# A change to a kernel

A Trainium2 kernel in raw Bass. Each change is traced through the code before it is run; then its result is given, and at the end why.

## The inputs

From the reference program:

~~~python
kernel_name = 'mk_gnn_resnorm_d2_gnn_r8_c1e341'
~~~

The reference program's inputs, by name, type and shape:

~~~text
x: float32 [6250, 256]
src: int32 [106250]
dst: int32 [106250]
edge_type_16: int32 [106250]
L0_gnn_relvectors: float32 [16, 256]
L0_gnn_w_ih: float32 [768, 256]
L0_gnn_w_hh: float32 [768, 256]
L0_gnn_b_ih: float32 [768]
L0_gnn_b_hh: float32 [768]
L1_gnn_W: float32 [256, 256]
~~~

## The kernel

This version passes the check below. Parts that the changes do not touch are left out, as marked.

~~~python
from contextlib import ExitStack
import concourse.bass as bass
from concourse import mybir
F32, BF16, F16, I32 = mybir.dt.float32, mybir.dt.bfloat16, mybir.dt.float16, mybir.dt.int32
ALU, ACT = mybir.AluOpType, mybir.ActivationFunctionType
AX_X = mybir.AxisListType.X
N, D, E, R = 6250, 256, 106250, 16
P = 128
NT = -(-N // P)
LAST = N - (NT - 1) * P
B = NT + 1
C = 832
# ... lines 13 to 17 left out
H = 8
NG = C // H
J = NG + NT - 1
S = 4
SC = 2 * H
KC = -(-C // P)
KROWS = [min(P, C - k * P) for k in range(KC)]
W0 = D + R
RS = W0 + R
FG = 7
U = 4
# ... lines 29 to 32 left out
CH = 4
G = C // CH
# ... lines 35 to 51 stand in the diff
W8 = 2 * U
COUNTING = 41
CLOSE = FIRST + COUNTING
PLACE = CLOSE + 2
PLAN = PLACE + 1
PERMUTE = PLACE + 8
BATCHES = (WIN - PERMUTE) // 2
SPLIT_LAG = 5
QUAD = SUB // CH * 4
LAST_ROOTS = ((44, 2), (46, 2), (48, 1))
LAST_NODES = {44: (40,), 45: (41,), 46: (42,), 47: (43, 44), 48: (45,), 49: (46, 47, 48)}
# ... lines 63 to 69 stand in the diff
class Count:
    def __init__(self, sem):
# ... lines 72 to 78 left out
        self.first, self.per = self.value(), per
# ... lines 80 to 83 left out
def build(nc, x, src, dst, etype, rel, w_ih, w_hh, b_ih, b_hh, w1, out, table0, gdram, xpd):
    ctx = ExitStack()
    with ctx:
        def sb(name, shape, dt=F32):
            return ctx.enter_context(nc.sbuf_tensor(name, shape, dt))
        def sem(name):
            return ctx.enter_context(nc.semaphore(name))
        ps = ctx.enter_context(nc.psum_tensor("ps", [P, 8, 512], F32))
        iota = sb("iota", [P, IO])
        iota_p = sb("iota_p", [P, CH])
        ones_16 = sb("ones_16", [P, P], F16)
        ident = sb("ident", [P, P])
        ones = sb("ones", [P, P])
        zero_bf = sb("zero_bf", [P, P], BF16)
        sums1 = sb("sums1", [P, B * D])
        taken = [0]
        def early(*shape, dt=F32):
# ... lines 101 to 103 left out
            words = size * (4 if dt in (F32, I32) else 2) // 4
            part = sums1[:, taken[0]:taken[0] + words]
            taken[0] += words
            assert taken[0] <= NT * D
            part = part if dt == F32 else part.bitcast(dt)
            if len(shape) == 2:
                part = part.rearrange("p (a b) -> p a b", a=shape[0])
            if len(shape) == 3:
                part = part.rearrange("p (a b c) -> p a b c", a=shape[0], b=shape[1])
# ... lines 113 to 123 left out
        begin_b = taken[0]
# ... lines 125 to 128 left out
        before = early(P)
# ... lines 130 to 134 left out
        def again(first, last):
            at = [first]
            def part(*shape, dt=F32):
                size = 1
                for d in shape:
                    size *= d
                words = size * (4 if dt in (F32, I32) else 2) // 4
                view = sums1[:, at[0]:at[0] + words]
                at[0] += words
                assert at[0] <= last, (at[0], last)
                view = view if dt == F32 else view.bitcast(dt)
                if len(shape) == 2:
                    view = view.rearrange("p (a b) -> p a b", a=shape[0])
                if len(shape) == 3:
                    view = view.rearrange("p (a b c) -> p a b c", a=shape[0], b=shape[1])
                return view
            return part
        wnat = again(end_a - 2 * C, end_a)(2 * G3 // P // 2, D), again(begin_b, begin_b + SUB * P)(2 * G3 // P // 2 + 2, D)
        first = again(begin_b + SUB * P, end_b)
# ... lines 154 to 158 left out
        wide = again(end_a, end_a + KC * P)(KC, P)
        second = again(0, 3 * C)
        degc = second(2, SUB // 2 * B)
        tot = second(CH, SUB // CH, B)
        base1 = second(CH, SUB // CH, B)
        third = again(3 * C, 4 * C)
# ... lines 165 to 176 stand in the diff
        def perm_set(hots, buckets):
            return hots(PB, P, dt=F16), buckets(PB, G, dt=F16), hots(PB, P, dt=F16), hots(PB, P, dt=F16)
        free = again(begin_b, begin_b + SUB * P)
# ... lines 180 to 184 left out
        beside = again(end_a, end_b)
# ... lines 186 to 189 left out
        beside = again(begin_b, end_b)
        gate = beside(2, 2 * D)
        yc, g_out, tA = beside(U, D), beside(2, D), beside(2, D)
        beside = again(end_b, end_b + 2 * W0 + D)
# ... lines 194 to 199 left out
        m16 = sb("m16", [P, C], F16)
        n16 = sb("n16", [P, C], F16)
# ... lines 202 to 205 left out
        col1 = sb("col1", [P, 3, CH])
        upto1 = sb("upto1", [P, CH])
# ... lines 208 to 213 stand in the diff
        plain = KC * P
        dst_c, next_c, src_c, typ_c = (
            rows[:, a * plain:(a + 1) * plain].bitcast(I32).rearrange("p (k s) -> p k s", k=KC) for a in range(4))
        chunk = rows[:, 4 * plain:6 * plain].rearrange("p (k s w) -> p k s w", k=KC, w=2)
        pay0 = rows[:, 6 * plain:6 * plain + 2 * C].rearrange("p (c w) -> p c w", w=2)
# ... lines 219 to 230 stand in the diff
        onehot = sb("onehot", [P, U, H, P])
        sums0 = sb("sums0", [P, B * W0])
        planes = onehot[:, :, :, :].rearrange("p u k v -> p (u k v)")
# ... lines 234 to 241 left out
        def late(*shape, dt=F32):
# ... lines 243 to 245 left out
            words = size * (4 if dt in (F32, I32) else 2) // 4
# ... lines 247 to 253 left out
        perm1 = perm_buffers(late)
        scratch1 = late(2 * G)
# ... lines 256 to 276 left out
        s_slot = [sem(f"s_slot_{k}") for k in range(SC)]
        s_deg_oh, s_deg_mm, s_own = sem("s_deg_oh"), sem("s_deg_mm"), per_layer("s_own")
        s_before, s_degc, s_tot, s_seen = sem("s_before"), sem("s_degc"), sem("s_tot"), sem("s_seen")
        s_o2, s_run, s_prod, s_part = sem("s_o2"), sem("s_run"), sem("s_prod"), sem("s_part")
        s_pm, s_pv, s_pp, s_ext = sem("s_pm"), sem("s_pv"), sem("s_pp"), sem("s_ext")
        s_node_rd = sem("s_node_rd")
        s_marks, s_marks_mm = sem("s_marks"), sem("s_marks_mm")
        s_grp, s_free = map(per_layer, ("s_grp", "s_free"))
        s_upto, s_upto_mm = sem("s_upto"), sem("s_upto_mm")
        s_chunk, s_past, s_plan_mm, s_plan_rd = sem("s_chunk"), sem("s_past"), sem("s_plan_mm"), sem("s_plan_rd")
        s_exp = sem("s_exp")
        s_rows = [sem(f"s_rows{k}") for k in range(S * H)]
        s_ids, s_oh, s_mm, s_acc = map(per_layer, ("s_ids", "s_oh", "s_mm", "s_acc"))
# ... lines 290 to 296 left out
        s_y, s_ve, s_yc, s_ct, s_ycT = (sem(n) for n in ("s_y", "s_ve", "s_yc", "s_ct", "s_ycT"))
        s_whole = sem("s_whole")
# ... lines 299 to 304 stand in the diff
            return t // U if t < LAST_ROOTS[0][0] else next(
                LAST_ROOTS[0][0] // U + k for k, (a, n) in enumerate(LAST_ROOTS) if a <= t < a + n)
# ... lines 307 to 314 left out
        def whole_chunks(engine, t, a, first, done):
            engine.dma_start(t[:, 0:KC - 1, :], a[first:first + (KC - 1) * P * P].rearrange("(k p s) -> p k s", p=P, s=P)
                             ).then_inc(done, 16)
        def last_chunk(engine, t, a, first, done):
            r, at = FULL - (KC - 1) * P, (KC - 1) * P * P + first
            engine.dma_start(t[0:r, KC - 1, :], a[at:at + r * P].rearrange("(p s) -> p s", s=P)).then_inc(done, 16)
            engine.dma_start(t[r:r + 1, KC - 1, 0:REST - first], a[FULL * P + first:E].rearrange("(p s) -> p s", p=1)
                             ).then_inc(done, 16)
        block = ctx.enter_context(nc.Block())
        @block.sync
        def _(sp):
            whole_chunks(sp, dst_c, dst, 0, s_dst_in)
            whole_chunks(sp, next_c, dst, 1, s_dst_in)
            sp.wait_ge(s_pad, 4)
            last_chunk(sp, dst_c, dst, 0, s_dst_in)
            last_chunk(sp, next_c, dst, 1, s_dst_in)
            for a, w in enumerate((w_ih, w_hh)):
                sp.dma_start(wnat[a][:, 0:G3 // P], w.rearrange("(k p) d -> p k d", p=P)).then_inc(s_w, 16)
            sp.dma_start(wnat[1][:, G3 // P:G3 // P + 2], w1.rearrange("(k p) d -> p k d", p=P)).then_inc(s_w, 16)
            sp.dma_start(rel_s[:, :], rel).then_inc(s_w, 16)
            for a, b in enumerate((b_ih, b_hh)):
                sp.dma_start(brow[a], b.rearrange("(a n) -> a n", a=1)).then_inc(s_w, 16)
# ... lines 337 to 341 left out
            def arrived(n, i, s, h):
                for k in range(h):
                    sp.wait_ge(s_rows[s * h + k], i * 16 + (n * NG // S * 16 + 16))
                sp.sem_inc(s_grp[n], 1)
            def groups(n, table, count, ring, h, steps):
                arrived(n, 0, 0, h)
                arrived(n, 0, 1, h)
                sp.wait_ge(s_plan_rd, n + 1)
                for i in range(count // ring - 1):
                    for s in range(ring):
                        done = sp.value_load(table[0:1, bass.ds(i * ring + s, 1)], min_val=1, max_val=steps)
                        sp.wait_ge(s_mm[n], done)
                        sp.sem_inc(s_free[n], 1)
                        arrived(n, i + (s + 2) // ring, (s + 2) % ring, h)
                for s in range(2, ring):
                    arrived(n, count // ring - 1, s, h)
# ... lines 358 to 362 left out
            sp.wait_ge(s_pp, NB + 2)
            for k in range(2):
                sp.wait_ge(s_gst[k], (OWN_A + 1 - k) // 2 * 16)
            own_rows(0, OWN_A // 2, P)
            own_rows(OWN_A // 2, OWN_A - OWN_A // 2, P)
            for k in range(2):
                sp.wait_ge(s_gst[k], (NT + 1 - k) // 2 * 16)
            sp.wait_ge(s_x1, NT)
            sp.wait_ge(s_sums0, 2)
# ... lines 372 to 378 stand in the diff
                             ).then_inc(s_ost, 16)
            for a, tiles in PUTS:
                sp.wait_ge(s_o, a + tiles)
                put(a, tiles, P)
            sp.wait_ge(s_od, NT - ROOTS[-1])
            put(ROOTS[-1], NT - 1 - ROOTS[-1], P)
            put(NT - 1, 1, LAST)
            sp.wait_ge(s_ost, (len(PUTS) + 2) * 16)
        @block.gpsimd
        def _(pool):
# ... lines 389 to 391 left out
            Q.memset(tidx[:, C:C + S * H], 0).then_inc(s_ones, 1)
            Q.memset(ones[:, :], 1.0).then_inc(s_ones, 1)
# ... lines 394 to 484 left out
        def _(dve):
# ... lines 486 to 488 left out
            def note(ins):
                order[0].add(ins)
            def settle():
                dve.wait_ge(order[0].sem, order[0].value())
            def step(ins):
                note(ins)
                settle()
# ... lines 496 to 499 left out
            def floor_of(out_ap, in_ap, unit):
                rounded(out_ap, in_ap, -(unit - 1) / 2, 1.0 / unit)
# ... lines 502 to 604 left out
            def one_hot(out_ap, keys, count, width):
                return V.tensor_tensor(
                    out_ap, ps[:, 6, 0:width].rearrange("p (a v) -> p a v", a=1).to_broadcast([P, count, width]),
                    keys.rearrange("p (k a) -> p k a", a=1).to_broadcast([P, count, width]), ALU.is_equal)
            def hots(j, h, tiles, load=None):
# ... lines 610 to 616 left out
                dest = dve.value_load(steps_v[0][0:1, bass.ds(j * 5 + 4, 1)], min_val=0,
                                      max_val=((S - 1) * H) * RS + W0)
# ... lines 619 to 630 left out
            def evict(j, h, at):
                dve.wait_ge(s_mm[0], j + 1)
                dve.wait_ge(s_acc[0], j + 2)
                dest = sums0[:, bass.ds(at, W0)]
                V.tensor_tensor(dest, dest, ps[:, h, 0:W0], ALU.add).then_inc(s_acc[0], 1)
            def walk(first, last, task=None):
                if first == 0:
                    dve.sem_inc(s_acc[0], 2)
                    for j in range(2):
                        hots(j, j, tiles_of(j))
                tiles = tiles_of(first + 2)
                for j in range(first, last):
                    if task:
                        task(j)
                    at = hots(j + 2, (j + 2) % U, tiles, lambda: sums_at(j))
                    if j < last - 1:
# ... lines 647 to 691 stand in the diff
                V.scalar_tensor_tensor(xp[:, k, 2 * D:G3], ps[:, 2, 0:D], 0.5, bias[:, 3 * D:4 * D],
                                       ALU.mult, ALU.add).then_inc(s_xpv, 1)
# ... lines 694 to 738 left out
            def places(r, h):
# ... lines 740 to 744 left out
                dve.wait_ge(s_part, r * (SUB // 2) + SUB // 2)
                V.tensor_tensor(prod, hots, ps[:, 4:6, 0:SUB // 2 * B], ALU.mult).then_inc(s_prod, 1)
# ... lines 747 to 751 left out
            def split_places(k):
# ... lines 753 to 755 left out
                dve.wait_ge(s_part, (k * 4 + 5) * (SUB // 2))
# ... lines 757 to 759 left out
                step(V.scalar_tensor_tensor(cells(m16[:, :]), cells(n16[:, :]), -float(P), cells(pos),
                                            ALU.mult, ALU.add))
            def chunk_columns():
# ... lines 763 to 772 stand in the diff
                    note(V.tensor_tensor_scan(cum[:, g, :], g1[:, g, :], z1[:, g, :], 0.0, ALU.add, ALU.add))
                settle()
                step(V.tensor_tensor(off, g1, cum, ALU.subtract))
# ... lines 776 to 778 left out
                diagonal = ident[0:NT, 0:NT].rearrange("p (a b) -> p a b", a=1).to_broadcast([NT, CH, NT])
                for c, r in enumerate((cum, dif, e1)):
# ... lines 781 to 787 stand in the diff
                floor_of(n_end[0:NT, :], col1[0:NT, 2, :], P)
                step(V.scalar_tensor_tensor(m_end[0:NT, :], n_end[0:NT, :], -float(P), col1[0:NT, 2, :],
                                            ALU.mult, ALU.add))
                for g in range(CH):
# ... lines 792 to 819 stand in the diff
                dve.wait_ge(s_pp, q + 1)
# ... lines 821 to 835 stand in the diff
                    dve.wait_ge(s_marks_mm, g)
                note(V.tensor_scalar(marks_n[0:NT, 0, :], iota[0:NT, 0:G], n_end[0:NT, g:g + 1], None, ALU.is_gt))
                note(V.tensor_scalar(marks_n[0:NT, 1, :], iota[0:NT, 0:G], n_end[0:NT, g:g + 1], None, ALU.is_equal))
                step(V.tensor_scalar(marks_m[0:NT, :], iota[0:NT, 0:P], m_end[0:NT, g:g + 1], None, ALU.is_ge))
                dve.sem_inc(s_marks, 1)
            def extract(g, scratch):
                part = slice(g * G, (g + 1) * G)
                hb, lo = scratch[:, 0:G], scratch[:, G:2 * G]
                dve.wait_ge(s_pp, (g + 1) * NB + 2)
                dve.wait_ge(s_marks_mm, g + 1)
                bank = 2 if g else 0
                step(V.tensor_scalar(hb, ps[:, 7, G:2 * G], -(P - 1) / 2, 1.0 / P, ALU.add, ALU.mult))
                step(V.tensor_scalar(hb, hb, MAGIC, None, ALU.add))
                step(V.tensor_scalar(hb, hb, MAGIC, None, ALU.subtract))
                step(V.scalar_tensor_tensor(lo, hb, -float(P), ps[:, 7, G:2 * G], ALU.mult, ALU.add))
                note(V.scalar_tensor_tensor(tkey[:, part], ps[:, bank, 0:G], float(P), lo, ALU.mult, ALU.add))
                step(V.scalar_tensor_tensor(hb, ps[:, 7, 0:G], 8.0, hb, ALU.mult, ALU.add))
                step(V.tensor_copy(tidx[:, part], hb))
                dve.sem_inc(s_ext, 1)
                dve.sem_inc(s_tix, G // (S1 * H1))
# ... lines 856 to 884 left out
            def node_beside(t, u, tiles, now=None, more=True):
                j = t + WIN
                at = hots(j + 2, (u + 2) % U, tiles, lambda: sums_at(j))
                tiles = tiles_of(j + 3) if more else None
# ... lines 889 to 899 left out
            def whole(t):
                dve.wait_ge(s_h, t + 1)
                part = sums1[:, t * D:(t + 1) * D]
                V.scalar_tensor_tensor(part, ps[:, (5, 7)[t % 2], 0:D], deg_rs[:, t:t + 1], sums0[:, t * W0:t * W0 + D],
                                       ALU.mult, ALU.add).then_inc(s_whole, 1)
            def spread(t, u):
                dve.wait_ge(s_whole, t + 1)
                dve.sem_inc(s_vgo, 1)
                note(V.bn_stats(st_all[:, u, :], sums1[:, bass.ds(t * D, D)]))
            def moments(u):
                settle()
                dve.sem_inc(s_vgo, 1)
                note(V.bn_aggr(mv_all[:, u, :], st_all[:, u, :]))
            def collect(t, tiles):
                settle()
                note(V.tensor_scalar(ve_all[:, bass.ds(t, tiles)], mv_all[:, 0:tiles, 1], EPS, None, ALU.add))
                note(V.tensor_scalar(mean_all[:, bass.ds(t, tiles)], mv_all[:, 0:tiles, 0], -1.0, None, ALU.mult))
            def final_roots(a, z):
                part = slice(a, z)
                settle()
                step(V.tensor_scalar(half_all[:, part], ve_all[:, part], -0.5, None, ALU.mult))
                roots(rs_all[:, part], ve_all[:, part], half_all[:, part], sq_all[:, part], root_all[:, part], ALU.add)
                step(V.tensor_tensor(mean_all[:, part], mean_all[:, part], rs_all[:, part], ALU.mult))
                dve.sem_inc(s_shift, 1)
            V.memset(zero_bf[:, :], 0.0).then_inc(s_zero, 1)
# ... lines 925 to 936 stand in the diff
            step(V.tensor_tensor(wide, dst_c, next_c, ALU.is_gt))
            step(V.reduce_sum(flag[:, 0:1], wide.rearrange("p k s -> p (k s)"), axis=AX_X))
# ... lines 939 to 1006 left out
            def placing_step(j):
# ... lines 1008 to 1014 left out
                if j == PLAN + 1:
                    degree_roots()
                if j == PLAN + 2:
                    plan_nodes()
                if j == PLAN + 4:
                    plan_groups()
                if j == PLAN + 6:
                    plan_releases()
                    dve.sem_inc(s_pp, 2)
                if r >= SPLIT_LAG and (r - SPLIT_LAG) % 4 == 0 and r < SPLIT_LAG + RND:
                    split_places((r - SPLIT_LAG) // 4)
                if j == WIN - 2:
# ... lines 1027 to 1038 left out
            dve.wait_ge(s_pp, BATCHES + 2)
            gates(0, 0)
            tiles = tiles_of(WIN + 2)
            for u in range(U):
                tiles = node_beside(u, u, tiles, BATCHES + u if u < 2 else None, u < U - 1)
            for i in range(4):
                tiles = tiles_of(i * W8 + (WIN + U + 2))
                for u in range(W8):
                    tiles = node_beside(i * W8 + (U + u), u, tiles, None, u < W8 - 1)
            tiles = tiles_of(WIN + U + 4 * W8 + 2)
            for u in range(2 * U):
                tiles = node_beside(U + 4 * W8 + u, u, tiles, None, u < 2 * U - 1)
            for t in range(J - WIN, NT):
# ... lines 1052 to 1055 left out
                if t == J - WIN:
                    dve.wait_ge(s_acc[0], J + 2)
                    extract(0, ttyp.bitcast(F32))
                for first, tiles in LAST_ROOTS:
                    if first + tiles - 1 == t:
                        node_roots(first, first % U, tiles)
            settle()
            step(V.memset(sums1[:, (NT - 1) * D:B * D], 0.0))
# ... lines 1064 to 1091 stand in the diff
                moments(t % U)
                if t == NT - 2:
# ... lines 1094 to 1096 left out
            for t in range(ROOTS[-1], NT):
                part = sums1[:, t * D:(t + 1) * D]
# ... lines 1099 to 1101 left out
        def _(act):
# ... lines 1103 to 1113 left out
            for w, (dest, bank) in enumerate(((tkey, 6), (ttyp, 2))):
                act.wait_ge(s_exp, w + 2)
                for c, (a, z) in enumerate(((0, 512), (512, C))):
                    A.copy(dest[:, a:z], ps[:, bank + c, 0:z - a]).then_inc(s_keys, 1)
            at = 0
            for dest in weight_tiles():
                act.wait_ge(s_wtr, at + 1)
                A.copy(dest, ps[:, TURN[at % len(TURN)], 0:P]).then_inc(s_wcp, 1)
# ... lines 1122 to 1289 left out
        def _(pe):
# ... lines 1291 to 1316 left out
            def count(ready, done):
                pe.wait_ge(ready, 1)
                M.matmul(ps[:, 2, 0:B], ones[:, :], counts[:, 0, :], start=True, stop=True)
                M.matmul(ps[:, 3, 0:B], before, counts[:, 0, :], start=True, stop=True).then_inc(done, 1)
# ... lines 1321 to 1325 left out
            def expand():
# ... lines 1327 to 1338 left out
                M.matmul(ps[:, 0, 0:B], ones[0:B, :], rowset[0:B, 7, :], start=False, stop=True).then_inc(s_cuts_mm, 1)
            def plan():
                pe.wait_ge(s_past, 1)
                pe.wait_ge(s_keys, 4)
                M.matmul(ps[:, 2, 0:J], ones[0:NT, :], past[0:NT, :], start=True, stop=True)
                M.matmul(ps[:, 3, 0:J], colrep[0:NT, :], past[0:NT, :], start=True, stop=True).then_inc(s_plan_mm, 1)
# ... lines 1345 to 1358 stand in the diff
                prod.then_inc(s_mm[n], 1)
            def walk(first, last, beside=None):
                for j in range(first, last):
# ... lines 1362 to 1373 stand in the diff
                                    start=start and a == 0, stop=not start and a + P >= width)
                return last
# ... lines 1376 to 1411 left out
            def x_unit(j):
                t = (j - FIRST) // 2
                if (j - FIRST) % 2 == 0 and t < NT:
                    hidden(t)
                elif (j - FIRST) % 2 and t + 1 < NT:
# ... lines 1417 to 1428 stand in the diff
                pe.wait_ge(s_upto, 2)
                for g in range(CH):
                    last = M.matmul(ps[64:65, 7, g * NG1:(g + 1) * NG1], upto1[0:NG1, g:g + 1], ident[0:NG1, 0:NG1],
                                    start=True, stop=True)
                last.then_inc(s_upto_mm, 1)
            def counting_step(j):
# ... lines 1435 to 1437 left out
                if j == CLOSE - 1:
                    clear(4, SUB // 2 * B, False)
                    clear(5, SUB // 2 * B, False).then_inc(s_deg_mm, 1)
# ... lines 1441 to 1450 left out
            def placing_step(j):
# ... lines 1452 to 1454 left out
                if j == PLAN:
                    plan_nodes()
                if j == PLAN + 2:
                    plan_groups()
                if j == PLAN + 4:
                    plan_releases()
                if j == PLAN + 6:
                    pe.wait_ge(s_plan_rd, 2)
                    begin_chunk(0)
                x_unit(j)
                if j >= PERMUTE + 2 and (j - PERMUTE) % 2 == 0:
                    q = (j - PERMUTE) // 2 - 1
                    pe.wait_ge(s_pm, q * 2 + 2)
                    batch(q, set_of(q))
            def batch(at, slot):
                pe.wait_ge(s_pv, at * (2 * PB) + 2 * PB)
                for k in range(PB):
                    for w in range(2):
                        last = M.matmul(ps[:, 7, w * G:(w + 1) * G], slot[2 + w][:, k, :], slot[1][:, k, :],
                                        start=False, stop=False)
                last.then_inc(s_pp, 1)
            def begin_chunk(g):
                if g:
                    pe.wait_ge(s_ext, g)
# ... lines 1479 to 1486 left out
            def counts_over(t, k):
# ... lines 1488 to 1490 left out
                M.transpose(ps[0:R, 2, D:D + P], red[:, k, D:W0], ident[:, :]).then_inc(s_cn, 1)
# ... lines 1492 to 1500 left out
            def inputs(t):
# ... lines 1502 to 1506 left out
                for c in range(2):
                    last = M.matmul(ps[:, 4, 0:D], redT[:, c * P:c * P + P], wT[:, 0, c, 2 * D:G3],
# ... lines 1509 to 1515 stand in the diff
                last.then_inc(s_ct, 1)
            def second(t):
                pe.wait_ge(s_ycT, t + 1)
                if t > 1:
                    pe.wait_ge(s_whole, t - 1)
                for c in range(2):
                    last = M.matmul(ps[:, (5, 7)[t % 2], 0:D], sT[:, t % 2, c * P:c * P + P], w1T[:, c, :],
                                    start=(c == 0), stop=(c == 1))
                last.then_inc(s_h, 1)
            def node_beside(t, u, now=None):
# ... lines 1526 to 1529 left out
                if now is not None:
                    pe.wait_ge(s_pm, now * 2 + 2)
# ... lines 1532 to 1557 left out
            pe.wait_ge(s_acc[0], J + 2)
            marks(0)
            for t in range(J - WIN, NT):
                if t < NT - 2:
                    counts_over(t + 2, t % 2)
                if t < NT - 1:
# ... lines 1564 to 1598 stand in the diff
    import numpy as _np
    import concourse.bacc as _bacc
# ... lines 1601 to 1615 left out
~~~

## The check

Each version is built for the chip and then run in the instruction-level simulator with its race detector on. The run must end, and the outputs must be finite and agree with the reference within bounds. A version can fail by a data race, a semaphore race, a deadlock, NaN or inf, wrong values, a read of memory that it has not written, or a refusal by the build. The simulator fills memory that was never written with NaN and refuses most reads of bytes that still belong to an earlier tile.

## Change 1, to the kernel above

~~~diff
--- before.py
+++ after.py
@@ -35,17 +35,28 @@
 H1 = 4
 S1 = 4
 NG1 = G // H1
-J1 = NG1 + NT - 1
+STEP1 = (2, 2, 2, 4)
+LONG = 3
+NH = tuple(G // h for h in STEP1)
+JH = tuple(n + NT - 1 for n in NH)
+AT1 = tuple(sum(JH[:g]) for g in range(CH + 1))
+J1 = AT1[CH]
+JL = AT1[LONG]
 SUB = 16
 RND = C // SUB
 PB = 8
 NB = G // PB
 LOOPED = NB // U * U
-THIRDS = NB // U
+SPOTS = tuple(q * 9 // 2 for q in range(NB))
+BATCH_LAG = 5
+MARK = SPOTS[-1] + 4
+EXTRACT = SPOTS[-1] + 12
+OWN_STEPS = 16
 ROOTS = (16, 32, 44)
 PUTS = ((0, 7), (7, 7), (14, 7), (21, 7), (28, 7), (35, 9))
 BANKS1 = (0, 1, 3, 4)
-IO = max(J, G)
+REST_AT = 512 - JH[LONG]
+IO = max(J, G, max(JH))
 WIN = NG + U
 OWN_A = 19
 OWN_B = 1 + -(-(NT - 1 - OWN_A) // FG)
@@ -63,7 +74,7 @@
 GUESS = 0x5f3759df
 MAGIC = 1.5 * 2.0 ** 23
 EPS = 1e-5
-assert NG1 + NT - 1 == J1 and PUTS[-1][0] + PUTS[-1][1] == ROOTS[-1] and S == S1 == U and NB - THIRDS * U == 2 and WIN + 3 * U + 4 * W8 == J and BATCHES + 2 == NB and WIN % U == 0 and (J1 - (3 * THIRDS + 2) * U) % (5 * U) == 0 and not any(t % U for t in ROOTS) and NT % 2 == 1 and NT % FG == 0 and NG % (2 * S) == 0 and NG1 // S1 % 2 == 1 and C % (2 * SC) == 0 and J % U == 0 and J1 % U == 0
+assert JH[0] == JH[1] == JH[2] and JL == 3 * JH[0] and JL <= 512 and SPOTS[-1] + BATCH_LAG + 1 < EXTRACT < NH[0] + 24 and REST_AT >= SUB // 2 * B and OWN_STEPS < 19 and not any(n % U for n in JH) and not any(n % (H1 * S1 // h) for n, h in zip(NH, STEP1)) and PUTS[-1][0] + PUTS[-1][1] == ROOTS[-1] and S == S1 == U and WIN + 3 * U + 4 * W8 == J and BATCHES + 2 == NB and WIN % U == 0 and not any(t % U for t in ROOTS) and NT % 2 == 1 and NT % FG == 0 and NG % (2 * S) == 0 and NG1 // S1 % 2 == 1 and C % (2 * SC) == 0 and J % U == 0 and J1 % U == 0
 assert C * P >= E and C % (S * H) == 0 and RND % U == 0 and SUB % CH == 0 and NG1 % S1 == 0 and G % PB == 0
 assert WIN >= NG + U and B * SUB <= 1024 and FIRST + 2 * (NT - 1) + 1 < WIN
 assert PLACE + RND - 1 < PLACE + SPLIT_LAG + RND - 4 < WIN and FIRST % 2 == 0 and RND % 4 == 0 and QUAD == 2 * PB
@@ -165,12 +176,12 @@
         t1, e1, st1, z1 = (third(CH, B) for _ in range(4))
         planned = again(0, 3 * C)
         g0, g1, cum, off, dif, sq = (planned(CH, B) for _ in range(6))
-        past1 = planned(CH, J1)
+        past1 = planned(J1)
         colrep1 = planned(CH, P)
         deg_half, deg_sq, deg_root = (planned(NT) for _ in range(3))
-        planned = again(begin_b, begin_b + SUB * P // 2)
-        node_t1 = planned(CH * J1)
-        grp1 = planned(CH * J1)
+        planned = again(begin_b, begin_b + SUB * P // 2 + P)
+        node_t1 = planned(J1)
+        grp1 = planned(J1)
         def perm_buffers(part):
             return [(part(PB, P, dt=F16), part(PB, G, dt=F16), part(PB, P, dt=F16), part(PB, P, dt=F16))
                     for _ in range(2)]
@@ -208,6 +219,7 @@
         counts = sb("counts", [P, 1, B])
         flag = sb("flag", [P, 1])
         flag_i = sb("flag_i", [P, 1], I32)
+        odd_p = sb("odd_p", [P, 1])
         limit_p, below, share_p = sb("limit_p", [P, 1]), sb("below", [P, 1]), sb("share_p", [P, 1])
         deg_rs = sb("deg_rs", [P, NT])
         rows = sb("rows", [P, (S * H + 1) * RS - R])
@@ -219,12 +231,12 @@
         brow = a32[0:1, 0:G3], b32[0:1, 0:G3]
         node_p = sb("node_p", [P, J + 2])
         upto = sb("upto", [P, 1])
-        steps_i = sb("steps_i", [65, CH * J1 * 2 + 8], I32)
+        steps_i = sb("steps_i", [65, J1 * 2 + 8], I32)
         steps_v = (steps_i[0:1, 0:(J + 2) * 5], steps_i[32:33, :])
         steps0 = steps_v[0].rearrange("p (j w) -> p j w", w=5)
         steps1 = steps_v[1].rearrange("p (j w) -> p j w", w=2)
         free_i, free1_i = steps_i[64:65, 0:P], steps_i[64:65, P:P + CH * NG1]
-        node_p1 = sb("node_p1", [P, CH * J1 + 4])
+        node_p1 = sb("node_p1", [P, J1 + 4])
         tkey = sb("tkey", [P, C])
         tidx = sb("tidx", [P, C + S * H], I32)
         ids = sb("ids", [P, 2, S * H], I32)
@@ -299,6 +311,10 @@
         s_rd, s_h, s_gev, s_x1, s_o = (sem(n) for n in ("s_rd", "s_h", "s_gev", "s_x1", "s_o"))
         def counted(j):
             return range((j - FIRST) * RND // COUNTING, (j - FIRST + 1) * RND // COUNTING)
+        def chunk_of(j):
+            return next((g for g in range(CH) if j < AT1[g + 1]), CH - 1)
+        def steps_of(g):
+            return slice(AT1[g], AT1[g + 1])
         def set_of(q):
             return perm0[2 if q == NB - 1 else q % 2]
         def group_of(t):
@@ -372,7 +388,8 @@
             for t in range(OWN_A, NT - 1, FG):
                 own_rows(t, min(FG, NT - 1 - t), P)
             own_rows(NT - 1, 1, LAST)
-            groups(1, free1_i, CH * NG1, S1, H1, CH * J1)
+            sp.sem_inc(s_grp[1], S1 - 1)
+            groups(1, free1_i, CH * NG1, S1, H1, J1)
             def put(t, tiles, rws):
                 sp.dma_start(out[bass.ds(t * P, rws + (tiles - 1) * P), :].rearrange("(s p) d -> p s d", p=rws),
                              sums1[0:rws, bass.ds(t * D, tiles * D)].rearrange("p (s d) -> p s d", d=D)
@@ -647,45 +664,44 @@
                         tiles = tiles_of(j + 3)
                     evict(j, j % 2, at)
             def walk_second(first, last, task=None, done=None):
-                body = last - first
                 def load(j):
-                    return dve.value_load(steps_v[1][0:1, bass.ds(j * 2 + 1, 1)], min_val=0,
-                                          max_val=NT * D + CH * NG1 - 1)
-                def node_hots(j, h, word):
-                    tiles = ((word & (D - 1)) * H1).with_bounds(min_val=0, max_val=C - H1)
+                    return dve.value_load(steps_v[1][0:1, bass.ds(j * 2 + 1, 1)], min_val=0, max_val=NT * D + D - 1)
+                def node_hots(j, word):
+                    g, h = chunk_of(j), j % U
+                    wide = STEP1[g]
+                    tiles = (word & (D - 1)).with_bounds(min_val=0, max_val=G - wide)
                     V.scalar_tensor_tensor(
-                        onehot[:, h, 0:H1, :],
-                        tkey[:, bass.ds(tiles, H1)].rearrange("p (k a) -> p k a", a=1).to_broadcast([P, H1, P]),
-                        node_p1[:, bass.ds(j, 1)],
-                        ps[:, 6, 0:P].rearrange("p (a v) -> p a v", a=1).to_broadcast([P, H1, P]),
+                        onehot[:, h, 0:wide, :],
+                        tkey[:, g * G:(g + 1) * G][:, bass.ds(tiles, wide)].rearrange("p (k a) -> p k a", a=1
+                                                                                     ).to_broadcast([P, wide, P]),
+                        node_p1[:, j:j + 1],
+                        ps[:, 6, 0:P].rearrange("p (a v) -> p a v", a=1).to_broadcast([P, wide, P]),
                         ALU.subtract, ALU.is_equal).then_inc(s_oh[1], 1)
                 if first == 0:
                     dve.sem_inc(s_acc[1], U)
                     for j in range(U - 1):
-                        node_hots(j, j, load(j))
-                for i in range((last - first) // body):
-                    words = {U - 1: load(i * body + (first + U - 1))}
-                    for u in range(body):
-                        j = i * body + (first + u)
-                        if task:
-                            task(i, u)
-                        if done is not None:
-                            whole(i * body + (done + u))
-                        node_hots(j + (U - 1), (j + U - 1) % U, words[u + U - 1])
-                        if done is not None:
-                            spread(i * body + (done + u), u % U)
-                        if u < body - 1:
-                            words[u + U] = load(j + U)
-                        word = words[u] if u in words else load(j)
-                        at = (word & (255 * D)).with_bounds(min_val=0, max_val=NT * D)
-                        dve.wait_ge(s_mm[1], j + 1)
-                        dve.wait_ge(s_acc[1], j + U)
-                        dest = sums1[:, bass.ds(at, D)]
-                        V.tensor_tensor(dest, dest, ps[:, BANKS1[j % U], 0:D], ALU.add).then_inc(s_acc[1], 1)
-                        if done is not None:
-                            moments(u % U)
-                            if u % U == U - 1:
-                                collect(i * body + (done + u - U + 1), U)
+                        node_hots(j, load(j))
+                words = {first + U - 1: load(first + U - 1)}
+                for j in range(first, last):
+                    if task:
+                        task(j)
+                    if done is not None:
+                        whole(j - first + done)
+                    node_hots(j + U - 1, words[j + U - 1])
+                    if done is not None:
+                        spread(j - first + done, (j - first) % U)
+                    if j < last - 1:
+                        words[j + U] = load(j + U)
+                    word = words[j] if j in words else load(j)
+                    at = (word & (255 * D)).with_bounds(min_val=0, max_val=NT * D)
+                    dve.wait_ge(s_mm[1], j + 1)
+                    dve.wait_ge(s_acc[1], j + U)
+                    dest = sums1[:, bass.ds(at, D)]
+                    V.tensor_tensor(dest, dest, ps[:, BANKS1[j % U], 0:D], ALU.add).then_inc(s_acc[1], 1)
+                    if done is not None:
+                        moments((j - first) % U)
+                        if (j - first) % U == U - 1:
+                            collect(j - first + done - U + 1, U)
             def add_x_part(t, k):
                 dve.wait_ge(s_xp, t + 1)
                 V.tensor_tensor(xp[:, k, 0:2 * D], ps[:, 3, :], bias[:, 0:2 * D], ALU.add).then_inc(s_xpv, 1)
@@ -763,10 +779,16 @@
                 for g in range(1, CH):
                     part = slice(g * G, (g + 1) * G)
                     step(V.tensor_scalar(n16[:, part], n16[:, part], float(g * G), None, ALU.subtract))
+            def plan_part(part):
+                if part.start < JL:
+                    return ps[:, 7, part]
+                return ps[:, 4, REST_AT + part.start - JL:REST_AT + part.stop - JL]
             def plan_columns():
-                floor_of(g0, st1, H1 * P)
+                for part in (slice(0, LONG), slice(LONG, CH)):
+                    floor_of(g0[:, part], st1[:, part], STEP1[part.start] * P)
                 step(V.tensor_scalar(cum, e1, 1.0, None, ALU.subtract))
-                floor_of(g1, cum, H1 * P)
+                for part in (slice(0, LONG), slice(LONG, CH)):
+                    floor_of(g1[:, part], cum[:, part], STEP1[part.start] * P)
                 step(V.tensor_tensor(g1, g1, g0, ALU.subtract))
                 step(V.tensor_scalar(g1, g1, 1.0, 1.0, ALU.add, ALU.max))
                 for g in range(CH):
@@ -781,7 +803,7 @@
                     step(V.tensor_tensor(sq[0:NT, :, 0:NT], r[0:NT, :, 0:NT], diagonal, ALU.mult))
                     step(V.reduce_sum(col1[0:NT, c, :], sq[0:NT, :, 0:NT], axis=AX_X))
                 for g in range(CH):
-                    note(V.tensor_scalar(past1[0:NT, g, :], iota[0:NT, 0:J1], col1[0:NT, 0, g:g + 1], None, ALU.is_ge))
+                    note(V.tensor_scalar(past1[0:NT, steps_of(g)], iota[0:NT, 0:JH[g]], col1[0:NT, 0, g:g + 1], None, ALU.is_ge))
                     note(V.tensor_scalar(colrep1[0:NT, g, :], ones[0:NT, :], col1[0:NT, 1, g:g + 1], None, ALU.mult))
                 settle()
                 dve.sem_inc(s_past, 1)
@@ -792,28 +814,41 @@
                     note(V.tensor_scalar(n_end[0:NT, g:g + 1], n_end[0:NT, g:g + 1], float(g * G), None, ALU.subtract))
             def plan_nodes():
                 dve.wait_ge(s_plan_mm, 2)
-                note(V.tensor_copy(node_t1, ps[:, 7, 0:CH * J1]))
-                note(V.tensor_scalar(node_p1[:, 0:CH * J1], ps[:, 7, 0:CH * J1], float(P), None, ALU.mult))
+                for part in (slice(0, JL), slice(JL, J1)):
+                    from_bank = plan_part(part)
+                    note(V.tensor_copy(node_t1[:, part], from_bank))
+                    note(V.tensor_scalar(node_p1[:, part], from_bank, float(P), None, ALU.mult))
                 settle()
                 dve.sem_inc(s_node_rd, 1)
             def plan_groups():
                 dve.wait_ge(s_plan_mm, 3)
                 for g in range(CH):
-                    part = slice(g * J1, (g + 1) * J1)
-                    step(V.scalar_tensor_tensor(grp1[:, part], ps[:, 7, part], float(g * NG1), iota[:, 0:J1],
-                                                ALU.add, ALU.add))
-                    step(V.tensor_scalar(grp1[:, part], grp1[:, part], float(g * NG1 + NG1 - 1), None, ALU.min))
-                    step(V.tensor_scalar(past1[0:NG1, g, :], grp1[0:NG1, part], iota_p[0:NG1, g:g + 1], None, ALU.is_le))
-                step(V.reduce_sum(upto1[0:NG1, :], past1[0:NG1], axis=AX_X))
+                    part = steps_of(g)
+                    step(V.tensor_tensor(grp1[:, part], plan_part(part), iota[:, 0:JH[g]], ALU.add))
+                    step(V.tensor_scalar(grp1[:, part], grp1[:, part], float(NH[g] - 1), None, ALU.min))
+                    step(V.tensor_scalar(past1[0:NG1, part], grp1[0:NG1, part],
+                                         (odd_p[0:NG1, 0:1] if g < LONG else iota_p[0:NG1, 0:1]), None, ALU.is_le))
+                step(V.reduce_sum(upto1[0:NG1, 0:LONG], past1[0:NG1, 0:JL].rearrange("p (g j) -> p g j", g=LONG),
+                                  axis=AX_X))
+                step(V.reduce_sum(upto1[0:NG1, LONG:CH], past1[0:NG1, JL:J1].rearrange("p (g j) -> p g j", g=CH - LONG),
+                                  axis=AX_X))
                 dve.sem_inc(s_upto, 1)
-                note(V.tensor_scalar(steps1[:, 0:CH * J1, 0], grp1[32:33, :], 1.0, None, ALU.add))
-                note(V.scalar_tensor_tensor(steps1[:, 0:CH * J1, 1], node_t1[32:33, :], float(D), grp1[32:33, :],
+                for g in range(CH):
+                    part = steps_of(g)
+                    note(V.tensor_scalar(steps1[:, part, 0], grp1[32:33, part],
+                                         float((g * NG1 + S1) * H1 // STEP1[g]), None, ALU.add))
+                settle()
+                for g in range(CH):
+                    part = steps_of(g)
+                    note(V.tensor_scalar(grp1[32:33, part], grp1[32:33, part], float(STEP1[g]), None, ALU.mult))
+                settle()
+                note(V.scalar_tensor_tensor(steps1[:, 0:J1, 1], node_t1[32:33, :], float(D), grp1[32:33, :],
                                             ALU.mult, ALU.add))
             def plan_releases():
                 dve.wait_ge(s_upto_mm, 2)
                 for g in range(CH):
                     part = slice(g * NG1, (g + 1) * NG1)
-                    note(V.tensor_scalar(free1_i[:, part], ps[64:65, 7, part], float(g * J1), None, ALU.add))
+                    note(V.tensor_scalar(free1_i[:, part], ps[64:65, 7, part], float(AT1[g]), None, ALU.add))
                 settle()
                 dve.sem_inc(s_plan_rd, 1)
             def offset_hots(q):
@@ -821,15 +856,19 @@
                 one_hot(set_of(q)[0], m16[:, bass.ds(q * PB, PB)], PB, P).then_inc(s_pm, 1)
             def bucket_hots(q):
                 one_hot(set_of(q)[1], n16[:, bass.ds(q * PB, PB)], PB, G).then_inc(s_pm, 1)
-            def permute_in(g, first, bufs, every, per):
-                def task(i, u):
-                    if u % every == 0:
-                        q = u // every
-                        slot = bufs[q % 2]
-                        at = i * per + (g * NB + first + q)
+            def second_tasks(g):
+                def task(j):
+                    k = j - AT1[g]
+                    if k in SPOTS:
+                        at = (g + 1) * NB + SPOTS.index(k)
+                        slot = perm1[at % 2]
                         dve.wait_ge(s_pp, at + 1)
-                        one_hot(slot[0], m16[:, bass.ds(at * PB, PB)], PB, P).then_inc(s_pm, 1)
-                        one_hot(slot[1], n16[:, bass.ds(at * PB, PB)], PB, G).then_inc(s_pm, 1)
+                        one_hot(slot[0], m16[:, at * PB:(at + 1) * PB], PB, P).then_inc(s_pm, 1)
+                        one_hot(slot[1], n16[:, at * PB:(at + 1) * PB], PB, G).then_inc(s_pm, 1)
+                    if k == MARK:
+                        mark(g + 1)
+                    if k == EXTRACT:
+                        extract(g + 1, scratch1)
                 return task
             def mark(g):
                 if g:
@@ -925,12 +964,13 @@
             note(V.memset(sums0[:, NT // 2 * W0:B * W0], 0.0))
             step(V.memset(steps_i[:, :], 0))
             note(V.memset(steps0[:, J:J + 2, 4:5], W0))
-            note(V.memset(node_p1[:, CH * J1:CH * J1 + 4], 0.0))
+            note(V.memset(node_p1[:, J1:J1 + 4], 0.0))
             step(V.memset(node_p[:, J:J + 2], 0.0))
             dve.wait_ge(s_const, 5)
             step(V.tensor_copy(before_16, before))
             dve.sem_inc(s_before, 1)
             note(V.tensor_scalar(limits, iota[:, 0:B], float(P), float(P), ALU.mult, ALU.add))
+            note(V.tensor_scalar(odd_p[:, :], iota_p[:, 0:1], 2.0, 1.0, ALU.mult, ALU.add))
             note(V.tensor_scalar(limit_p[:, :], iota_p[:, 0:1], float(P), float(P), ALU.mult, ALU.add))
             note(V.memset(counts[:, 0, :], 0.0))
             dve.wait_ge(s_dst_in, 96)
@@ -1064,28 +1104,17 @@
             dve.sem_inc(s_sums0, 1)
             dve.wait_ge(s_x1, NT)
             dve.wait_ge(s_own[0], 2 * 16)
-            for g in range(CH):
-                at = g * J1
-                if g == CH - 1:
-                    walk_second(at, at + NG1)
-                    walk_second(at + NG1, at + NG1 + 2)
-                    for a, z in zip((0,) + ROOTS, ROOTS):
-                        walk_second(at + NG1 + 2 + a, at + NG1 + 2 + z, done=a)
-                        final_roots(a, z)
-                    walk_second(at + NG1 + 2 + ROOTS[-1], at + J1, done=ROOTS[-1])
-                    break
+            for g in range(LONG):
                 if g == 0:
-                    walk_second(at, at + 3 * U, permute_in(1, 0, perm1, 3, U))
+                    walk_second(0, OWN_STEPS, second_tasks(0))
                     dve.wait_ge(s_own[1], OWN_B * 16)
-                    walk_second(at + 3 * U, at + THIRDS * 3 * U, permute_in(1, U, perm1, 3, U))
-                else:
-                    walk_second(at, at + THIRDS * 3 * U, permute_in(g + 1, 0, perm1, 3, U))
-                at += THIRDS * 3 * U
-                walk_second(at, at + U, permute_in(g + 1, THIRDS * U, perm1, 2, 2))
-                mark(g + 1)
-                walk_second(at + U, at + 2 * U)
-                extract(g + 1, scratch1)
-                walk_second(at + 2 * U, (g + 1) * J1)
+                walk_second(AT1[g] + (OWN_STEPS if g == 0 else 0), AT1[g + 1], second_tasks(g))
+            at = JL + NG1
+            walk_second(JL, at + 2)
+            for a, z in zip((0,) + ROOTS, ROOTS):
+                walk_second(at + 2 + a, at + 2 + z, done=a)
+                final_roots(a, z)
+            walk_second(at + 2 + ROOTS[-1], J1, done=ROOTS[-1])
             for t in range(NT - 3, NT):
                 whole(t)
                 spread(t, t % U)
@@ -1345,14 +1374,21 @@
                 pe.wait_ge(s_upto, 1)
                 M.matmul(ps[64:65, 2, 0:P], upto[:, 0:1], ident[:, :], start=True, stop=True).then_inc(s_upto_mm, 1)
             def walk_step(n, width, j, u):
-                q, stride = ((H, RS), (H1, D))[n]
+                g = chunk_of(j)
+                q, stride = (H, RS) if n == 0 else (STEP1[g], D)
                 h = (u % 2, BANKS1[u % U])[n]
-                group = pe.value_load(steps_v[n][0:1, bass.ds(j * (5, 2)[n] + (3, 0)[n], 1)], min_val=1,
-                                      max_val=(NG, CH * NG1)[n])
-                at = ((group - 1) & (S - 1)) * (q * stride)
+                if n == 0:
+                    group = pe.value_load(steps_v[0][0:1, bass.ds(j * 5 + 3, 1)], min_val=1, max_val=NG)
+                    ready, at = group, ((group - 1) & (S - 1)) * (q * stride)
+                else:
+                    parts = H1 // q
+                    word = pe.value_load(steps_v[1][0:1, bass.ds(j * 2, 1)], min_val=S1 * parts,
+                                         max_val=(CH * NG1 + S1) * parts)
+                    ready = word if parts == 1 else (word >> 1).with_bounds(min_val=S1, max_val=CH * NG1 + S1)
+                    at = (word & (S1 * parts - 1)) * (q * stride)
                 pe.wait_ge(s_acc[n], j + 1)
                 pe.wait_ge(s_oh[n], (j + 1) * (2 - n))
-                pe.wait_ge(s_grp[n], group)
+                pe.wait_ge(s_grp[n], ready)
                 for k in range(q):
                     prod = M.matmul(ps[:, h, 0:width], onehot[:, u % U, k, :],
                                     rows[:, bass.ds(at + k * stride, width)], start=(k == 0), stop=(k == q - 1))
@@ -1362,12 +1398,11 @@
                     walk_step(0, W0, j, j % U)
                     if beside:
                         beside(j)
-            def walk_second(first, last, body, beside=None):
-                for i in range((last - first) // body):
-                    for u in range(body):
-                        walk_step(1, D, i * body + (first + u), u)
-                        if beside:
-                            beside(i, u)
+            def walk_second(first, last, beside=None):
+                for j in range(first, last):
+                    walk_step(1, D, j, j % U)
+                    if beside:
+                        beside(j)
             def clear(bank, width, start=True):
                 for a in range(0, width, P):
                     last = M.matmul(ps[:, bank, a:min(a + P, width)], zero_bf[:, :], zero_bf[:, 0:min(P, width - a)],
@@ -1417,12 +1452,14 @@
                     turn_x(t + 1, (t + 1) % 2)
             def plan_nodes():
                 pe.wait_ge(s_past, 2)
-                M.matmul(ps[:, 7, 0:CH * J1], ones[0:NT, :], past1[0:NT].rearrange("p g j -> p (g j)"),
-                         start=True, stop=True).then_inc(s_plan_mm, 1)
+                M.matmul(ps[:, 4, REST_AT:512], ones[0:NT, :], past1[0:NT, JL:J1], start=True, stop=True)
+                M.matmul(ps[:, 7, 0:JL], ones[0:NT, :], past1[0:NT, 0:JL], start=True, stop=True
+                         ).then_inc(s_plan_mm, 1)
             def plan_groups():
                 pe.wait_ge(s_node_rd, 1)
-                for g in range(CH):
-                    last = M.matmul(ps[:, 7, g * J1:(g + 1) * J1], colrep1[0:NT, g, :], past1[0:NT, g, :],
+                M.matmul(ps[:, 4, REST_AT:512], colrep1[0:NT, LONG, :], past1[0:NT, JL:J1], start=True, stop=True)
+                for g in range(LONG):
+                    last = M.matmul(ps[:, 7, steps_of(g)], colrep1[0:NT, g, :], past1[0:NT, steps_of(g)],
                                     start=True, stop=True)
                 last.then_inc(s_plan_mm, 1)
             def plan_releases():
@@ -1509,7 +1546,7 @@
                                     start=(c == 0), stop=(c == 1))
                 last.then_inc(s_gi, 1)
             def turn_sums(t):
-                pe.wait_ge(s_acc[1], (CH - 1) * J1 + NG1 + t + U)
+                pe.wait_ge(s_acc[1], JL + NG1 + t + U)
                 pe.wait_ge(s_ycT, t)
                 for c in range(2):
                     last = M.transpose(ps[:, 2, c * P:c * P + P], sums1[:, t * D + c * P:t * D + c * P + P], ident[:, :])
@@ -1564,35 +1601,26 @@
                     inputs(t + 1)
                 if t < NT - 2:
                     sums_over(t + 2, t % 2)
-            for g in range(CH):
-                at = g * J1
-                if g == CH - 1:
-                    walk_second(at, at + NG1, NG1)
-                    pe.wait_ge(s_ext, CH)
-                    for t in range(NT - 1):
-                        walk_step(1, D, at + NG1 + t, t % U)
-                        if t:
-                            second(t - 1)
-                        turn_sums(t)
-                    second(NT - 2)
-                    turn_sums(NT - 1)
-                    second(NT - 1)
-                    break
-                ahead = (g + 1) * NB
-                def earlier(i, u):
-                    k = i * 3 * U + u
-                    if k > 3 and k % 3 == 1:
-                        batch(ahead + k // 3 - 1, perm1[(k // 3 - 1) % 2])
-                def rest(i, u):
-                    if u in (1, 3, 5):
-                        batch(ahead + THIRDS * U + u // 2 - 1, perm1[(u // 2 + 1) % 2])
-                    if u == 6:
+            for g in range(LONG):
+                def beside(j):
+                    k = j - AT1[g] - BATCH_LAG
+                    if k in SPOTS:
+                        at = (g + 1) * NB + SPOTS.index(k)
+                        batch(at, perm1[at % 2])
+                    if k == SPOTS[-1] + 1:
                         marks(g + 1)
                 begin_chunk(g + 1)
-                walk_second(at, at + THIRDS * 3 * U, 3 * U, earlier)
-                at += THIRDS * 3 * U
-                walk_second(at, at + 2 * U, 2 * U, rest)
-                walk_second(at + 2 * U, (g + 1) * J1, (g + 1) * J1 - at - 2 * U)
+                walk_second(AT1[g], AT1[g + 1], beside)
+            walk_second(JL, JL + NG1)
+            pe.wait_ge(s_ext, CH)
+            for t in range(NT - 1):
+                walk_step(1, D, JL + NG1 + t, t % U)
+                if t:
+                    second(t - 1)
+                turn_sums(t)
+            second(NT - 2)
+            turn_sums(NT - 1)
+            second(NT - 1)
 _INS = ['x', 'src', 'dst', 'edge_type_16', 'L0_gnn_relvectors', 'L0_gnn_w_ih', 'L0_gnn_w_hh', 'L0_gnn_b_ih',
         'L0_gnn_b_hh', 'L1_gnn_W']
 def kernel(**inputs):
~~~

### Trace

1. Hunks in order.
 - Constants: `STEP1=(2,2,2,4)`, NH=(104,104,104,52), JH=(152,152,152,100), AT1=(0,152,304,456,556), J1=556, JL=456; SPOTS from 0 to 112, MARK=116, EXTRACT=124, REST_AT=412.
 - Asserts.
 - `past1` becomes flat; `node_t1` and `grp1` take J1 words each, in a region wider by P words.
 - New `odd_p`; `steps_i` and `node_p1` grow.
 - `chunk_of`, `steps_of`.
 - Sync adds 3 to `s_grp[1]`; release bound J1.
 - DVE `walk_second` unrolled, with per-chunk width.
 - Planning moves chunk 3 to PSUM bank 4, columns 412:512.
 - Step words, `plan_releases` and `second_tasks` rewritten; memset of the `node_p1` tail.
 - DVE main loop, PE `walk_step`, plan matmuls, `turn_sums` and PE main loop follow.

2. Asserts. JL=3*152=456≤512. 112+5+1=118<124<128. REST_AT 412≥400. 16<19. 152 and 100 divide by 4. 104%8=0 and 52%4=0. J1=556 divides by 4. All hold.

3. Space in overlays. The first `planned`: 6*200=1200, +556=1756, +512=2268, +147=2415, against 3*C=2496. The second: 2*556=1112, against 1024+128=1152. Does the extra P overlap a live buffer? The `free` lines at 180 to 184 are left out, so only the assert is confirmed. SBUF growth is 1248+624+4 bytes plus padding; the total cannot be formed.

4. Step counts. A node takes floor((e-1)/(q*P))-floor(s/(q*P))+1 steps, so a chunk needs at most NH+NT-1: 104+48=152 and 52+48=100. `floor_of(g0[:, part], st1[:, part], STEP1[part.start] * P)` uses start 0 (2) and start 3 (4), the right widths. `iota[:, 0:JH[g]]` needs 152 of IO=208.

5. Plan matmuls. Bank 7 takes 456 columns and bank 4 takes 100, both within one bank. `plan_part(steps_of(3))` gives 412 to 512, matching the writer. The bank 4 matmul is issued before the bank 7 one that increments `s_plan_mm`; matmuls complete in order, so both have landed. Each DVE instruction has only one PSUM tensor input.

6. Bank 4 also holds `ps[:, 4:6, 0:SUB // 2 * B]` (columns 0:400) for `places`. Columns are disjoint, but a bank collision and the clearing by `start=True` both go by bank. Can PE write while DVE reads? PE's plan_nodes waits `s_past` 2; plan_groups waits `s_node_rd`, given after DVE's bank 4 reads settle; plan_releases waits `s_upto` 2, given after the group reads. Thus PE sits blocked at PLAN+2 and PLAN+4 until DVE, two steps behind in code position PLAN+2 and PLAN+4, has read. The part matmuls of step PLAN+3 and later are behind that block in PE's queue. If `places(r)` comes before the plan call in each DVE step, its read is older in a strict FIFO. The exact lines (1008-1014, 1452-1454) are left out. A part group straddling the plan matmul would lose its bits, yet groups closed per part would not. No printed line shows a straddle.

7. Releases. For g<3, `odd_p` is 2p+1 (`iota_p[:, 0:1]`, 2.0, 1.0), so group p is released after all steps with pair≤2p+1. For p=51 this is 103, the clamp, so count 152. AT1[g] is added. For g=3 `iota_p` column 0 gives p, with chunk-relative groups clamped at 51. `upto1` receives columns 0:3 and 3:4 from the two reductions, all four. `odd_p` is noted and settled long before.

8. Step words. Word 0 = pair+(52g+4)*2 for g<3. Chunk 0, pair 0: 8, ready=8>>1=4, ring position 8&7=0. Chunk 1, pair 5: 112+5=117, ready 58=52+2+4, position 5, element 5*512, which is slot 2, second half: ring group 54&3=2, agrees. Chunk 3, group 51: 160+51=211, ready 211, 211&3=3, ring (207&3)=3. Ready was group+1 and is now group+4; `sp.sem_inc(s_grp[1], S1 - 1)` supplies 3. The highest arrival is 208+3=211, so the last wait is met. Bounds 8..424 and 4..212 contain these.

9. Word 1 = node*256+grp*STEP. The scaling of `grp1[32:33]` follows a settle after word 0 was written. Highest: 49*256+206, within NT*D+D-1. Tile 206≤G-2 and 204≤G-4. The mask 255*D recovers node*D. `plan_releases` settles before `s_plan_rd`.

10. DVE walk. j=0: hots 0,1,2 are made, then words[3]; hots(3) goes to slot 3. At j=16 (second call) words starts at 19, and 16,17,18 come from `load(j)`. At j=149, hots(152) uses chunk 1, width 2, and tkey columns 208 onward; `extract(1)` wrote them at k=124 with settles. At j=555, words[558] was loaded at 554: index 1117<1120, zeroed; `node_p1` column 558 is within 560 and memset. Slot reuse: hots(j+3) overwrites step j-1's slot, after DVE waited `s_mm[1]` for j.

11. Own rows. The first 16 steps touch node≤15 since each node has at least one step; `OWN_A`=19 tiles are covered by `s_own[0]`. The wait for `s_own[1]` precedes j=16.

12. Permutation. The hot for batch q waits `s_pp`≥at+1, meaning batch at-2 is done; 2 was preloaded. That batch is at PE step SPOTS[q-2]+5=SPOTS[q]-4. DVE at step SPOTS[q] has already supplied hots through SPOTS[q]+2, so PE can get there. Buffer at%2 matches the old parity, as NB=26, U and 24 are even. Last batch at k=117, marks at 118, DVE mark at 116, extract at 124 waiting `s_pp` 54 and `s_marks_mm` 2 for chunk 1: PE reaches 118 with hots made by step 115. No cycle.

13. Ring progress. Sync needs done(n-2) before arrived(n). Group 52 needs done(50), group 53 needs done(51)=152 steps. Step 152 uses pairs in group 52, so PE is not blocked by its own future. The Pool index for group 52 comes from extract at step 124, before.

14. Tail. PE: 456..507, then 508+t for t=0..47 ends at 555; 508%4=0, so `t % U` equals j%U. DVE: 456..509, 510+a..510+z, then 554,555 with done=44, leaving 46,47,48 as printed. whole(t) at 510+t waits second(t), after walk_step 509+t, whose hots came at 506+t. `turn_sums(t)` waits 512+t, evict 507+t, which is the latest step that node t can have (51+t). Closed. `s_own` and `s_ext` waits remain.

15. Weighing. Every printed arithmetic path agrees. The riskiest new access is chunk 3's plan in bank 4 beside the placing counts; `pe.wait_ge(s_node_rd, 1)` and the `s_upto` wait 2 close the plan reads, while the order against `places` rests on omitted lines, as does the overlay's extra P words. The forecast is a pass, with a bank or overlay conflict as the remaining risk.

Verdict before the run: it passes the check (chance of passing: 76 in 100).

### Result

The version failed with a data race.

~~~text
PsumBankConflict: PSUM bank conflict (core 0): DVE READ(ps) and the earlier PE WRITE(ps) both use PSUM bank 4, partitions 0-31, and nothing orders them: the earlier instruction is PE instruction #1495 and engine DVE is only synchronized with PE instructions through #1494.
Prior Instruction I-42760 :  PE Matmult wait:S[s_past]>=2 out=[dt.float32@ps_set+2460:[[4096, 128], [1, 100]]] in=[dt.float32@sums1_set+1656:[[12800, 49], [1, 100]], dt.float32@ones_set:[[128, 49], [1, 128]]] start_tensor_calc=True stop_tensor_calc=True tile_size=(64, 128) tile_position=(0, 0) 
Current Instruction I-10432 : DVE TensorTensor wait:S[s_part]>=24 out=[dt.float32@sums1_set+10336:[[12800, 128], [1, 800]]] in=[dt.float16@sums1_set+19072:[[25600, 128], [1, 800]], dt.float32@ps_set+2048:[[4096, 128], [512, 2], [1, 400]]] op=AluOpType.mult  update:S[s_prod]++1
~~~

## Trying a fix

Step 6 of the trace feared this fault: bank 4's chunk 3 plan beside `places`. `s_part` 24 is `places` round 2, where DVE is synchronized with PE only through #1494; the `s_past` 2 matmul is #1495. Its `s_past` wait does not cover that read. Bank 1 below has printed ordering in both directions.

~~~diff
--- before.py
+++ after.py
@@ -66,4 +66,6 @@
 PLACE = CLOSE + 2
 PLAN = PLACE + 1
+REST_BANK = (PLAN + 1) % 2
+assert REST_AT >= W0
 PERMUTE = PLACE + 8
 BATCHES = (WIN - PERMUTE) // 2
@@ -783,5 +785,5 @@
                 if part.start < JL:
                     return ps[:, 7, part]
-                return ps[:, 4, REST_AT + part.start - JL:REST_AT + part.stop - JL]
+                return ps[:, REST_BANK, REST_AT + part.start - JL:REST_AT + part.stop - JL]
             def plan_columns():
                 for part in (slice(0, LONG), slice(LONG, CH)):
@@ -1453,10 +1455,12 @@
             def plan_nodes():
                 pe.wait_ge(s_past, 2)
-                M.matmul(ps[:, 4, REST_AT:512], ones[0:NT, :], past1[0:NT, JL:J1], start=True, stop=True)
+                pe.wait_ge(s_acc[0], PLAN + 2)
+                M.matmul(ps[:, REST_BANK, REST_AT:512], ones[0:NT, :], past1[0:NT, JL:J1], start=True, stop=True)
                 M.matmul(ps[:, 7, 0:JL], ones[0:NT, :], past1[0:NT, 0:JL], start=True, stop=True
                          ).then_inc(s_plan_mm, 1)
             def plan_groups():
                 pe.wait_ge(s_node_rd, 1)
-                M.matmul(ps[:, 4, REST_AT:512], colrep1[0:NT, LONG, :], past1[0:NT, JL:J1], start=True, stop=True)
+                pe.wait_ge(s_acc[0], PLAN + 4)
+                M.matmul(ps[:, REST_BANK, REST_AT:512], colrep1[0:NT, LONG, :], past1[0:NT, JL:J1], start=True, stop=True)
                 for g in range(LONG):
                     last = M.matmul(ps[:, 7, steps_of(g)], colrep1[0:NT, g, :], past1[0:NT, steps_of(g)],
~~~

Bank 1 holds walk sums only in columns 0:272. `s_acc[0]` at PLAN + 2 and PLAN + 4 puts both matmuls after the evictions of steps PLAN - 1 and PLAN + 1. The waits on `s_node_rd` and `s_upto` keep steps PLAN + 3 and PLAN + 5 off the bank during plan reads; evictions cover the walk writes before them. Left-out users of bank 1 and the wider overlay remain risks, so a pass is likely but not certain. Chance of passing: 72 in 100.

The patched version passed the check.

The pass confirms that moving chunk 3's plan from bank 4 to bank 1 removes the reported conflict and shows no second one; it was not run on a chip. This is a cure, and all step widths stay. The two `s_acc[0]` waits only bring forward the counts that `walk_step` at PLAN + 1 and PLAN + 3 asks for. Neither wait was tested alone. The assert `REST_AT >= SUB // 2 * B` now guards nothing.

## Why change 1 failed

The rule that decides the case goes by bank and partitions: the Trainium skill's PSUM page asks for a guard by bank and quadrant, not by address, so unused columns of a bank that another engine reads are no shelter. Before the change the whole plan stood in bank 7, away from the banks of `places`.

By that page a chip would be harmed if the two accesses overlap in time: status 1004 and mostly wrong read data. Not run on a chip.

The trace in hindsight. Step 6 asked the right question, including "a bank collision and the clearing by `start=True` both go by bank", then listed "PE's plan_nodes waits `s_past` 2" as if that ordered the bank. The blocking it relied on begins with `s_node_rd`, after the `plan_nodes` write has already been issued.

It also argued from DVE queue order, that a read older than the DVE plan call is safe. FIFO order on DVE does not hold back PE, and PE may write while that older read runs.

The printed pair was enough to suspect a failure: the read waits on `s_part`, the write on `s_past`, and no printed wait before the write depends on the `s_prod` increment of this read. Step 15 ranked this place as riskiest, but it left the order against `places` to omitted lines and still forecast a pass.

The overlay's extra P words, its other doubt, caused no failure in the run of the patched version.

To carry over. When a change places a new matmul output in unused columns of a PSUM bank that another engine reads or writes in the same quadrants, find for each of those accesses the wait that puts it before the matmul or after it. Disjoint columns do not order the two, and neither does a wait that PE makes only before a later matmul.
